# A change to a kernel

A Trainium2 kernel in raw Bass. Each change is traced through the code before it is run; then its result is given, and at the end why.

## The inputs

The reference program's inputs, by name, type and shape:

~~~text
x: float32 [128, 32, 256]
ctx_768: float32 [128, 257, 192]
L0_xattn_Wq: float32 [256, 512]
L0_xattn_Wk: float32 [192, 512]
L0_xattn_Wv: float32 [192, 512]
L0_xattn_Wo: float32 [512, 256]
L0_xattn_bo: float32 [256]
L0_attn_ln_g: float32 [256]
L0_attn_ln_b: float32 [256]
L0_attn_Wx: float32 [256, 256]
L0_attn_Ww: float32 [256, 256]
L0_attn_bw: float32 [256]
L0_attn_Wk: float32 [256, 256]
L0_attn_Wv: float32 [256, 256]
L0_attn_Wr: float32 [256, 256]
L0_attn_Wo: float32 [256, 256]
L0_ffn_U1: float32 [256, 64]
L0_ffn_V1: float32 [64, 1024]
L0_ffn_b1: float32 [1024]
L0_ffn_U2: float32 [1024, 64]
L0_ffn_V2: float32 [64, 256]
L0_ffn_b2: float32 [256]
~~~

## The kernel

This version passes the check below. Parts that the changes do not touch are left out, as marked.

~~~python
from contextlib import ExitStack
import concourse.bass as bass
import concourse.mybir as mybir
import numpy as np
F32 = mybir.dt.float32
F32R = mybir.dt.float32r
U8 = mybir.dt.uint8
ACT = mybir.ActivationFunctionType
ALU = mybir.AluOpType
AX = mybir.AxisListType
B, S, D = 128, 32, 256
L, C = 257, 192
H, DH = 8, 64
INNER = H * DH
F, R = 1024, 64
G = 8
NG = B // G
T = G * S
P = 128
LP = L + 1
LT = 2
# ... lines 22 to 25 left out
START = ["WV0", "WV1", "XT", "XT3", "Pf", "q0", "q1", "H0", "H1", "Y1", "Qk0", "Qk1", "q2", "H2", "H3", "Qk2", "Qk3",
# ... lines 27 to 42 left out
A_STEPS = {"XT"} | {f"q{p}" for p in range(4)} | {f"Qk{h}" for h in range(H)}
C_STEPS = {f"H{i}" for i in range(4)} | {"XT3", "Pf", "Qf", "Y3"}
# ... lines 45 to 52 left out
    def at(self, per_group, k):
        return self.register * per_group + (self.plus * per_group + k)
class Phase:
    def __init__(self, which, m):
        self.which, self.m = which, m
        self.a, self.b, self.c = {
            "a": (Group(0, 0), None, None), "ab": (Group(0, 1), Group(0, 0), None),
            "abc": (Group(m, 2), Group(m, 1), Group(m, 0)),
            "bc": (None, Group(0, NG - 1), Group(0, NG - 2)), "c": (None, None, Group(0, NG - 1))}[which]
# ... lines 62 to 65 left out
    def before(self, count):
        total = 0
        for which in ("a", "ab", "abc", "bc"):
            if which == self.which:
                return total if which != "abc" else self.m * count(which) + total
            total += count(which) * (NG - 2 if which == "abc" else 1)
        return total
def order_of(which):
    phase = Phase(which, 0)
    return [n for n in BANK_ORDER if phase.has(n)]
def bank_of(phase, name):
    return order_of(phase.which).index(name) % BANKS
def filled(phase, name, k=1):
    bank = bank_of(phase, name)
    here = order_of(phase.which).index(name) // BANKS + k
    return phase.before(lambda which: len(order_of(which)[bank::BANKS])) + here
def y2_before(phase):
    size = {which: len(order_of(which)) for which in ("ab", "abc", "bc")}
    assert size["ab"] % BANKS == size["abc"] % BANKS
    bank = (size["bc" if phase.which == "c" else "abc"] - 1) % BANKS
    return bank, phase.before(lambda which: len(order_of(which)[bank::BANKS]))
class Chain:
    def __init__(self, engine, sem, setup, counts):
        self.engine, self.sem, self.setup, self.counts = engine, sem, setup, counts
        self.k, self.base = 0, 0
    def begin(self, phase):
        self.k = 0
        self.base = phase.before(lambda which: self.counts[which]) + self.setup
# ... lines 94 to 104 left out
def build(nc, a, out):
    with ExitStack() as ctx:
        def sb(name, shape, dt=F32):
            return ctx.enter_context(nc.sbuf_tensor(name, shape, dt))
# ... lines 109 to 112 left out
        wq = sb("wq", [P, 2, INNER])
        wk = sb("wk", [P, 4, 256])
        wv_w = sb("wv", [P, 2, H, DH])
        wo = sb("wo", [P, 4, D])
        w2 = sb("w2", [P, 3, 2, D])
        wz = sb("wz", [P, 2, D])
        wo2 = sb("wo2", [P, 2, D])
        u1, u2 = sb("u1", [P, 2, 2 * R]), sb("u2", [P, 8, R])
        v1, v2 = sb("v1", [P, F]), sb("v2", [P, D])
        bo, b2 = sb("bo", [P, D]), sb("b2", [P, D])
        vecs = sb("vecs", [P, 16])
        ident_r = sb("ident_r", [P, P], F32R)
        ident = ident_r[:].bitcast(F32)
# ... lines 126 to 139 stand in the diff
        tailc = sb("tailc", [P, 4, 256], F32R)
        xin, xb, x12 = (sb(n, [P, 2, D]) for n in ("xin", "xb", "x12"))
        xn = sb("xn", [P, 2, D])
        stats, mv = sb("stats", [P, 2, 6]), sb("mv", [P, 3, 2, 2])
        ve, rstd = sb("ve", [P, 3, 2]), sb("rstd", [P, 4, 2])
        at, vt = sb("at", [P, 2, T]), sb("vt", [P, 2, T])
        fw = sb("fw", [P, 2 * T])
        ob = vt
        s2 = sb("s2", [P, 8, P])
        pf, qf = sb("pf", [P, T]), sb("qf", [P, T])
        KB = 1024
        base = (nc.sbuf_usable_end - 88 * KB) // 32 * 32
        assert nc.sbuf_base <= base, (nc.sbuf_base, base)
        def at_(name, shape, dt, offset):
            return nc.alloc_sbuf_tensor_at(name, shape, dt, offset=base + offset)
        hid = at_("hid", [P, 8, T], F32, 0)
        o_ = at_("o", [P, 4, T], F32, 8 * KB)
        rhat = at_("rhat", [P, LEVELS, 2 * T], F32, 0)
        khat = at_("khat", [P, LEVELS, 2 * T], F32, 8 * KB)
        xt = at_("xt", [P, 2, T], F32, 14 * KB)
        xt3 = at_("xt3", [P, 2, T], F32, 6 * KB)
        xn3 = at_("xn3", [P, 2, D], F32, 0)
        xt1 = at_("xt1", [P, 2, T], F32, 80 * KB)
        qs = at_("qs", [P, 4, T], F32, 84 * KB)
        kt = at_("kt", [P, 2, T], F32, 80 * KB)
        rt_ = at_("rt", [P, 2, T], F32, 82 * KB)
# ... lines 166 to 173 stand in the diff
        acc = ps("acc", [P, 2, 256])
        gb = [ps(f"gb{i}", [P, 2, 256]) for i in range(BANKS)]
        wa_in, wb_in, x_in, out_done, scratch_in = (
            sem(n) for n in ("wa_in", "wb_in", "x_in", "out_done", "scratch_in"))
        tailc_in = [sem(f"tailc_in{i}") for i in range(2)]
        ctxt_in = [sem(f"ctxt_in{i}") for i in range(2)]
# ... lines 180 to 188 stand in the diff
        x_v = a["x"].rearrange("(g t p) d -> g p t d", g=NG, p=P)
        out_v = out.rearrange("(g t p) d -> g p t d", g=NG, p=P)
        ctxt_v, ctxn_v = a["ctx_t"], a["ctx_n"]
        scratch = nc.dram_tensor("tail_scratch", [3, B, 256], F32, kind="Internal").ap()
        wk_raw = at_("wk_raw", [P, 4, 256], F32, 24 * KB)
        wxt_raw = at_("wxt_raw", [P, 2, D], F32, 12 * KB)
        ww_raw = at_("ww_raw", [P, 2, D], F32, 14 * KB)
        tail_raw = at_("tail_raw", [P, C], F32, 44 * KB)
        tail3 = at_("tail3", [P, 3, 256], F32R, 48 * KB)
        bw_raw = at_("bw_raw", [P, 2], F32, 52 * KB)
        ident_raw = at_("ident_raw", [P, P], F32, 53 * KB)
        mask_raw = at_("mask_raw", [P, LEVELS, P], F32, 54 * KB)
        LOADS_A = [(tail_raw[:], a["ctx_tail"]), (wq[:], a["wq"]), (ident_raw[:], a["ident"]),
# ... lines 202 to 209 left out
        def turns(engine, body):
            body(Phase("a", 0))
            body(Phase("ab", 0))
            with engine.Fori(0, NG - 2) as m:
                body(Phase("abc", m))
            body(Phase("bc", 0))
            body(Phase("c", 0))
        @block.sync
        def _(sp):
            for dst, src in LOADS_A:
                sp.dma_start(dst, src).then_inc(wa_in, 16)
            def body(ph):
                g = ph.a
# ... lines 223 to 233 stand in the diff
                        sp.wait_ge(s["acc_ready"], g.at(G, 2 * pair - 2))
                    i = 2 * (pair % 2)
                    sp.dma_start(tailc[0:3, i:i + 2].bitcast(F32), scratch[:, bass.ds(g.index * G + 2 * pair, 2)])\
                        .then_inc(tailc_in[pair % 2], 16)
                if not first:
                    sp.wait_ge(s["xb_ready"], g.at(1, 0))
                sp.dma_start(xin[:], x_v[g.index]).then_inc(x_in, 16)
                load_t(0)
                load_t(1)
                load_n(0)
                load_n(1)
                if first:
                    sp.wait_ge(scratch_in, 16)
# ... lines 247 to 255 left out
            with sp.Fori(0, NG - 2) as m:
                body(Phase("abc", m))
        @block.tensor
        def _(pe):
            mm = nc.tensor.matmul
            def body(ph):
                ga, gp, gc = ph.a, ph.b, ph.c
                taken = []
                def wz_product():
                    pe.wait_ge(wb_in, W_B)
                    for i in range(2):
                        for j in range(2):
                            last = mm(gb[3][:, i], wxt_raw[:, j, i * P:(i + 1) * P], ww_raw[:, j], start=j == 0,
                                      stop=j == 1)
                    last.then_inc(s["wz_psum"], 1)
                if ph.which == "a":
                    pe.wait_ge(s["wa_ready"], 1)
                if ph.which == "ab":
                    pe.wait_ge(s["wz_ready"], 1)
# ... lines 275 to 283 left out
                def drained(name):
                    order = order_of(ph.which)
# ... lines 286 to 289 left out
                def turn(name):
                    ln = 0 if name == "XT" else int(name[2]) - 1
                    x_ = xn3 if ln == 2 else xn
                    out_ = tile(name)
                    pe.wait_ge(s["xn_ready"], norms_done(ph, ln))
                    for t in range(2):
                        for c in range(2):
                            last = nc.tensor.transpose(out_[:, c, t * P:(t + 1) * P],
                                                       x_[:, t, c * P:(c + 1) * P], ident)
                    done(name, last)
                def q(p):
                    out_ = tile(f"q{p}")
                    drained("XT")
# ... lines 303 to 309 stand in the diff
                        c_ = slice(c * P, (c + 1) * P)
                        last_even = mm(even[:, c], wk[0:64, p, c_], qs[0:64, p], start=True, stop=True)
                        last_odd = mm(odd[:, c], wk[64:128, p, c_], qs[64:128, p], start=True, stop=True)
# ... lines 313 to 366 stand in the diff
                    if p == 0:
                        pe.wait_ge(s["pc_ready"], gp.at(G, G))
                    for i in range(2):
                        for c in range(2):
                            for r0 in (0, 64):
                                h = 4 * p + 2 * i + r0 // 64
                                last = mm(out_[r0:r0 + 64, i], wv_w[:, c, h], pc[:, c, h], start=c == 0,
                                          stop=c == 1)
                    done(f"WV{p}", last)
                def y1():
                    out_ = tile("Y1")
                    drained("WV1")
                    for t in range(2):
                        t_ = slice(t * P, (t + 1) * P)
                        for p in range(4):
                            last = mm(out_[:, t], o_[:, p, t_], wo[:, p], start=p == 0, stop=p == 3)
                    done("Y1", last)
                def project(name):
# ... lines 385 to 387 left out
                    for o in range(2):
                        for c in range(2):
                            last = mm(out_[:, o], w[:, c, o * P:(o + 1) * P], xt[:, c], start=c == 0,
                                      stop=c == 1)
                    done(name, last)
                def v():
                    out_ = tile("v")
                    for t in range(2):
                        for c in range(2):
                            last = mm(out_[:, t], xt[:, c, t * P:(t + 1) * P], w2[:, 1, c], start=c == 0,
                                      stop=c == 1)
                    done("v", last)
                def s_tiles(name):
# ... lines 401 to 407 left out
                    for c in range(2):
                        cols = slice(c * T + t * P, c * T + t * P + P)
                        for l in range(2):
                            l_ = slice(l * P, (l + 1) * P)
                            last_even = mm(even[:, c, l_], khat[0:64, l0 + l, cols], rhat[0:64, l0 + l, cols],
                                           start=True, stop=True)
                            last_odd = mm(odd[:, c, l_], khat[64:128, l0 + l, cols], rhat[64:128, l0 + l, cols],
# ... lines 415 to 417 left out
                def o2_():
# ... lines 419 to 421 left out
                    for j in range(8):
                        t, h = j // 4, j % 4
                        r0 = 64 * (h % 2)
                        last = mm(out_[r0:r0 + 64, h // 2, t * P:(t + 1) * P],
                                  vt[:, t, h * 64:(h + 1) * 64], s2[:, j], start=True, stop=True)
                    done("O2", last)
                def y2():
                    out_ = tile("Y2")
                    drained("O2")
                    for t in range(2):
                        for c in range(2):
                            last = mm(out_[:, t], o2[:, c, t * P:(t + 1) * P], wo2[:, c], start=c == 0,
                                      stop=c == 1)
                    done("Y2", last)
                def pf_():
                    out_ = tile("Pf")
                    drained("XT3")
                    for c in range(2):
                        last = mm(out_[:, 0], u1[:, c], xt3[:, c], start=c == 0, stop=c == 1)
                    done("Pf", last)
                def hidden(i):
                    even, odd = tile(f"H{i}"), tile(f"H{i + 1}")
                    drained("Pf")
                    for c in range(2):
                        f = (2 * i + 2 * c) * P
                        last_even = mm(even[:, c], v1[0:64, f:f + P], pf[0:64], start=True, stop=True)
                        last_odd = mm(odd[:, c], v1[64:128, f + P:f + 2 * P], pf[64:128], start=True, stop=True)
                    done(f"H{i}", last_even)
                    done(f"H{i + 1}", last_odd)
                def qf_():
                    out_ = tile("Qf")
                    drained("H3")
                    for c in range(8):
                        r0 = 64 * (c % 2)
                        last = mm(out_[r0:r0 + 64, 0], u2[:, c], hid[:, c], start=c < 2, stop=c > 5)
                    done("Qf", last)
                def y3():
                    out_ = tile("Y3")
                    drained("Qf")
                    for t in range(2):
                        last = mm(out_[:, t], qf[:, t * P:(t + 1) * P], v2[:], start=True, stop=True)
                    done("Y3", last)
                steps = {"Y1": y1, "v": v, "O2": o2_, "Y2": y2, "Pf": pf_, "Qf": qf_, "Y3": y3}
                for n in ("XT", "XT2", "XT3"):
                    steps[n] = lambda n=n: turn(n)
                for i in range(2):
                    steps[f"WV{i}"] = lambda i=i: wv(i)
                for n in "zkr":
# ... lines 470 to 476 stand in the diff
                    steps[f"H{i}"] = lambda i=i: hidden(i)
                for n in PAIRS.values():
                    steps[n] = lambda: None
                for n in START:
                    if ph.has(n):
                        steps[n]()
                if ga:
                    score(0)
                for n in AFTER_SCORE:
                    if ph.has(n):
                        steps[n]()
                for b in range(G):
                    if ga:
                        turn_probs(b)
# ... lines 491 to 499 stand in the diff
                    if ga:
                        pv(b)
                    for n in FILL2[b]:
                        if ph.has(n):
                            steps[n]()
                    if ph.which == "a" and b == 3:
                        wz_product()
            turns(pe, body)
        @block.scalar
        def _(act):
            go = nc.scalar.activation
            def body(ph):
                ga, gp, gc = ph.a, ph.b, ph.c
                def wait_tile(name):
                    bank = bank_of(ph, name)
                    act.wait_ge(bank_filled[bank], filled(ph, name))
# ... lines 516 to 534 stand in the diff
                        go(probs[:, r, 0:L], scores[:, r, 0:L], ACT.Exp, bias=nmax[:, r:r + 1],
                           accum_out=rsum[:, r:r + 1]).then_inc(s["exp_ready"], 1)
                    if b > 0:
                        tail_out(b - 1)
# ... lines 539 to 547 stand in the diff
                       ACT.Copy).then_inc(s["pc_ready"], 1)
                def step(n):
                    if n in ("Y1", "Y2", "Y3") or n[0] == "S":
                        return
                    t = wait_tile(n)
                    if n == "XT":
                        drain(n, go(xt1[:], t[:], ACT.Copy))
                    elif n == "XT2":
                        for c in range(2):
                            last = go(xt[:, c], t[:, c], ACT.Identity, scale=vecs[:, c:c + 1],
                                      bias=vecs[:, 2 + c:3 + c])
                        drain(n, last)
                    elif n == "XT3":
                        drain(n, go(xt3[:], t[:], ACT.Copy))
                    elif n[0] == "q":
# ... lines 563 to 571 stand in the diff
                        for c in range(2):
                            last = go(at[:, c], t[:, c], ACT.Tanh, scale=0.5, bias=vecs[:, 4 + c:5 + c])
                        last.then_inc(s["tanh_ready"], 1)
                        act.wait_ge(s["tanh_ready"], gp.at(2, 1))
                        drain(n, go(at[:], at[:], ACT.Copy, scale=-0.5, bias=0.5))
                    elif n == "r":
                        go(rt_[:], t[:], ACT.Tanh, scale=0.5).then_inc(s["tanh_ready"], 1)
                        act.wait_ge(s["tanh_ready"], gp.at(2, 2))
                        drain(n, go(rt_[:], rt_[:], ACT.Copy, scale=0.5, bias=0.5))
                    elif n == "k":
                        drain(n, go(kt[:], t[:], ACT.Copy))
                    elif n == "v":
                        if gc:
                            act.wait_ge(out_done, gc.at(16, 16))
                        drain(n, go(vt[:], t[:], ACT.Copy))
                    elif n == "O2":
                        drain(n, go(o2, t[:], ACT.Copy))
                    elif n == "Pf":
                        drain(n, go(pf[:], t[:, 0], ACT.Copy))
                    elif n[0] == "H":
                        i = int(n[1])
                        for c in range(2):
                            f = 4 * (i // 2) + 2 * c + i % 2
                            last = go(hid[:, f], t[:, c], ACT.Gelu_apprx_tanh, bias=vecs[:, 6 + f:7 + f])
# ... lines 596 to 609 stand in the diff
                    if ph.has(n):
# ... lines 611 to 624 stand in the diff
                            step(n)
                    if ga:
                        pc_hi(b)
                    for n in FILL2[b]:
                        if ph.has(n):
                            step(n)
                    if ph.which == "a" and b == 1:
                        act.wait_ge(wb_in, W_B)
                    if gc and b == 1:
                        act.wait_ge(bank_drained[bank_of(ph, "Y3")], filled(ph, "Y3"))
                        act.dma_start(out_v[gc.index], ob[:]).then_inc(out_done, 16)
            act.wait_ge(wa_in, W_A)
            for dst, src in LOADS_B:
                act.dma_start(dst, src).then_inc(wb_in, 16)
            act.wait_ge(s["tail_split"], 1)
            act.dma_start(scratch.rearrange("r b c -> b r c"), tail3[:].bitcast(F32)).then_inc(scratch_in, 16)
            act.wait_ge(s["wa_ready"], 1)
            turns(act, body)
            act.wait_ge(out_done, 16 * NG)
        @block.vector
        def _(dve):
            v_ = nc.vector
            chain = Chain(dve, s["dve_chain"], DVE_SETUP, DVE_LINKS)
            link, sign, need = chain.link, chain.sign, chain.need
            for buf in (tailp[:].bitcast(F32), s2[:], tail3[:].bitcast(F32), ptt[:].bitcast(F32),
                        tailc[:].bitcast(F32)):
                v_.memset(buf, 0.0)
# ... lines 652 to 658 stand in the diff
            v_.tensor_copy(tail3[:, 2, 0:C], tail_raw[:])
            v_.tensor_tensor(tail3[:, 1, 0:P], tail_raw[:, 0:P], tail3[:, 0, 0:P].bitcast(F32), ALU.subtract)
            for i in (0, 2):
                last = v_.tensor_tensor(tail3[:, i, C:256], tail_raw[:, P:C], tail3[:, 0, P:C].bitcast(F32),
                                        ALU.subtract)
            last.then_inc(s["tail_split"], 1)
            v_.tensor_copy(ident_r[:], ident_raw[:])
            v_.tensor_copy(mask[:], mask_raw[:])
            v_.tensor_scalar(vecs[:, 4:6], bw_raw[:], 0.5, None, ALU.mult)
            v_.tensor_scalar(wk[:], wk_raw[:], SCALE, None, ALU.mult).then_inc(s["wa_ready"], 1)
            assert chain.k == DVE_SETUP, chain.k
            def body(ph):
                ga, gp, gc = ph.a, ph.b, ph.c
                chain.begin(ph)
                held, marks = [], {}
                def wait_tile(name):
                    bank = bank_of(ph, name)
                    dve.wait_ge(bank_filled[bank], filled(ph, name))
                    return gb[bank]
                def drain(name, last):
                    last.then_inc(bank_drained[bank_of(ph, name)], 1)
# ... lines 680 to 693 left out
                def norm_apply(x, ln):
# ... lines 695 to 697 left out
                    for t in range(2):
                        last = v_.tensor_scalar(xn_[:, t], x[:, t], mv[:, ln, t, 0:1], rstd[:, k, t:t + 1],
                                                ALU.subtract, ALU.mult)
                    last.then_inc(s["xn_ready"], 1)
                def nmaxs(b):
                    for r in range(2):
                        dve.wait_ge(s["scores_ready"], ga.at(2 * G, 2 * b + r + 1))
                        v_.tensor_reduce(nmax[:, r:r + 1], scores[:, r, 0:L], AX.X, ALU.max, negate=True)\
                            .then_inc(s["nmax_ready"], 1)
                def norm_probs(b):
                    dve.wait_ge(s["exp_ready"], ga.at(2 * G, 2 * b + 2))
                    link(v_.reciprocal(rinv[:], rsum[:]))
                    for r in range(2):
                        last = v_.tensor_scalar(probs[:, r, 0:L], probs[:, r, 0:L], rinv[:, r:r + 1], None,
                                                ALU.mult)
                    last.then_inc(s["probs_ready"], 1)
                def tail_parts(b):
                    dve.wait_ge(s["probs_ready"], ga.at(G, b + 1))
# ... lines 716 to 725 stand in the diff
                    a4, f4, b4, p4 = (x.rearrange("p (n i) -> p n i", i=4)
                                      for x in (a_flat, fw[:], bw_[:], pw[:]))
                    def two(x, l):
                        return x.rearrange("p (m h i) -> p m h i", h=2, i=2 << l)
                    i = int(n[1]) if n[-1].isdigit() else 0
                    if n == "f1":
                        dve.wait_ge(bank_drained[bank_of(ph, "z")], filled(ph, "z"))
                        marks[n] = sign(v_.tensor_scalar(f4[:, :, 1:2], a4[:, :, 1:2], A_MIN, None, ALU.max))
                    elif n[0] == "f":
                        need(marks[f"f{i - 1}"])
                        out_ = v_.scalar_tensor_tensor(f4[:, :, i:i + 1], a4[:, :, i:i + 1], A_MIN,
                                                       f4[:, :, i - 1:i], ALU.max, ALU.mult)
                        if i == 3:
# ... lines 739 to 741 left out
                    elif n[0] == "i":
# ... lines 743 to 751 left out
                    elif n == "pw":
# ... lines 753 to 755 left out
                    elif n == "bw":
# ... lines 757 to 760 left out
                    elif n == "k1":
# ... lines 762 to 764 left out
                    elif n[0] == "b":
                        if i == 1:
                            dve.wait_ge(s["khat1_ready"], gp.at(1, 1))
                        else:
                            dve.wait_ge(s["hat_ready"], hats_done(gp, "k2")[0])
                        b_, p_ = two(a_flat, i), two(pw[:], i)
                        marks[n] = sign(v_.tensor_tensor(
                            b_[:, :, 0], b_[:, :, 0],
                            p_[:, :, 1, (2 << i) - 1:2 << i].to_broadcast([P, 2 * T // (4 << i), 2 << i]),
                            ALU.mult))
                    else:
                        dve.wait_ge(s["hat_ready"], hats_done(gp, f"r{i}")[0])
                        need(marks[f"b{i}"])
                        p_ = two(pw[:], i)
                        v_.tensor_tensor(p_[:, :, 1], p_[:, :, 1],
                                         p_[:, :, 0, (2 << i) - 1:2 << i].to_broadcast(
# ... lines 781 to 794 stand in the diff
                        drain(n, v_.tensor_tensor(x12[:], wait_tile(n)[:], xb[:], ALU.add))
                    elif n[0] == "S":
                        j, l0 = int(n[2]), 0 if n[1] == "a" else 2
                        t = wait_tile(n)
                        if l0:
                            own_drain(f"Sa{j}")
                        first = 4 * (j // 2) + j % 2
                        k = 0
                        for l in range(2):
                            hold(k)
                            i = v_.copy_predicated(
                                s2[:, first:first + 3:2],
                                mask[:, l0 + l:l0 + l + 1].to_broadcast([P, 2, P]), t[:, :, l * P:(l + 1) * P])
                            if l == 0:
                                k = sign(i)
                        drain(n, i)
                    elif n == "Y2":
# ... lines 812 to 816 left out
                    elif n == "Y3":
                        t = wait_tile(n)
                        dve.wait_ge(s["ob_ready"], gc.at(1, 1))
                        drain(n, v_.tensor_tensor(ob[:], t[:], ob[:], ALU.add))
                    elif n in GAP_STEPS:
# ... lines 822 to 831 left out
                for n in START:
                    if n == "WV0" and ga:
                        norm_apply(xin, 0)
                    if n == "WV1" and gc:
                        norm_apply(x12, 2)
                    if n == "Qk1" and gp:
                        own_drain("Y1")
                        norm_stats(x12, 1)
                    if n == "q3" and gp:
                        norm_apply(x12, 1)
                    if ph.has(n):
                        step(n)
                if ga:
                    nmaxs(0)
                    norm_probs(0)
                    tail_parts(0)
# ... lines 848 to 854 stand in the diff
                    if ga and b + 1 < G:
                        norm_probs(b + 1)
                        tail_parts(b + 1)
                    gap(b, 2)
                    gap(b, 3)
                    if ph.which == "a" and b == 4:
                        dve.wait_ge(s["wz_psum"], 1)
                        v_.tensor_copy(wz[:], gb[3][:]).then_inc(s["wz_ready"], 1)
                if ph.which != "c":
                    assert chain.k == DVE_LINKS[ph.which], chain.k
            turns(dve, body)
        @block.gpsimd
        def _(pool):
            p_ = nc.gpsimd
            chain = Chain(pool, s["pool_chain"], 0, POOL_LINKS)
            def body(ph):
                ga, gp, gc = ph.a, ph.b, ph.c
# ... lines 872 to 891 stand in the diff
                    if ln == 1:
                        link(i)
                        link(p_.tensor_tensor(rstd[:, 3], mv[:, 1, :, 1], rstd[:, 1], ALU.mult))
                        link(p_.tensor_tensor(rstd[:, 3], rstd[:, 3], rstd[:, 1], ALU.mult))
                        link(p_.tensor_tensor(rstd[:, 3], rstd[:, 3], eps2[:], ALU.add))
                        link(p_.tensor_tensor(rstd[:, 3], rstd[:, 3], half, ALU.pow))
                        i = p_.tensor_tensor(rstd[:, 3], rstd[:, 3], rstd[:, 1], ALU.mult)
                    i.then_inc(s["rstd_ready"], 1)
                def hat(n):
                    l = int(n[1])
                    if n[0] == "r":
                        if l == 0:
                            pool.wait_ge(bank_drained[bank_of(ph, "r")], filled(ph, "r"))
# ... lines 905 to 907 left out
                        i = p_.tensor_tensor(rhat[:, l], rt_[:].rearrange("p c t -> p (c t)"),
                                             (pw if l else fw)[:], ALU.mult)
                    else:
                        if l == 0:
                            pool.wait_ge(bank_drained[bank_of(ph, "k")], filled(ph, "k"))
                            pool.wait_ge(s["inv_ready"], gp.at(1, 1))
                        if l == 3:
                            pool.wait_ge(bank_filled[bank_of(ph, "v")], filled(ph, "v"))
                        i = p_.tensor_tensor(khat[:, l], kt[:].rearrange("p c t -> p (c t)"),
                                             at[:].rearrange("p c t -> p (c t)") if l else bw_[:], ALU.mult)
                    i.then_inc(s["hat_ready"], 1)
                if ga:
                    rstds(0)
                if gc:
# ... lines 922 to 934 stand in the diff
                    p_.tensor_tensor(xb[:], xin[:], bo[:].rearrange("p (o d) -> p o d", o=1).to_broadcast([P, 2, D]),
                                     ALU.add).then_inc(s["xb_ready"], 1)
                for b in range(G):
# ... lines 938 to 948 stand in the diff
                if ph.which != "c":
                    assert chain.k == POOL_LINKS[ph.which], chain.k
            pool.wait_ge(s["wa_ready"], 1)
            turns(pool, body)
def hats_done(group, *names):
    return [group.at(HATS, HAT_ORDER.index(n) + 1) for n in names]
def norms_done(phase, ln):
    here = [l for l, group in ((0, phase.a), (2, phase.c), (1, phase.b)) if group]
    return phase.before({"a": 1, "ab": 2, "abc": 3, "bc": 2}.get) + here.index(ln) + 1
def level_masks():
    t = np.arange(P)
    key, query = t[:, None], t[None, :]
# ... lines 961 to 966 left out
def kernel(x, ctx_768, L0_xattn_Wq, L0_xattn_Wk, L0_xattn_Wv, L0_xattn_Wo, L0_xattn_bo, L0_attn_ln_g,
# ... lines 968 to 972 left out
    ctx_t = np.zeros((B, P, 2, LP), c.dtype)
    ct = c.transpose(0, 2, 1)
    ctx_t[:, :, 0, :L] = ct[:, :P]
    ctx_t[:, :64, 1, :L] = ct[:, P:]
    ctx_t[:, 64:, 1, :L] = ct[:, P:]
    ctx_n = np.ascontiguousarray(c[:, :LT * P].reshape(B, LT, P, C).transpose(0, 2, 1, 3))
    wk = np.asarray(L0_xattn_Wk).T.reshape(H // 2, P, C).transpose(1, 0, 2)
    wk = np.ascontiguousarray(np.concatenate([wk, wk[:, :, P:]], 2))
    wv = np.asarray(L0_xattn_Wv).reshape(C, H, DH)
# ... lines 982 to 988 left out
    arrays = {
        "x": np.ascontiguousarray(np.asarray(x).reshape(B * S, D)), "ctx_t": ctx_t, "ctx_n": ctx_n,
        "ctx_tail": np.ascontiguousarray(c[:, L - 1]),
# ... lines 992 to 1004 left out
    out = nc.dram_tensor("out", (B * S, D), F32, kind="ExternalOutput").ap()
    build(nc, a, out)
    r = run_bass_kernel_spmd(nc, [{f"in_{n}": v for n, v in arrays.items()}], core_ids=[0])
    return r.results[0]["out"].reshape(B, S, D)
~~~

## The check

Each version is built for the chip and then run in the instruction-level simulator with its race detector on. The run must end, and the outputs must be finite and agree with the reference within bounds. A version can fail by a data race, a semaphore race, a deadlock, NaN or inf, wrong values, a read of memory that it has not written, or a refusal by the build. The simulator fills memory that was never written with NaN and refuses most reads of bytes that still belong to an earlier tile.

## Change 1, to the kernel above

~~~diff
--- before.py
+++ after.py
@@ -126,14 +126,9 @@
         mask = sb("mask", [P, LEVELS, P], U8)
         raw_t = [sb(f"raw_t{i}", [P, 2, LP]) for i in range(2)]
         raw_n = [sb(f"raw_n{i}", [P, LT, C]) for i in range(2)]
-        t0h = [sb(f"t0h{i}", [P, LP], F32R) for i in range(2)]
-        t0l = [sb(f"t0l{i}", [P, LP], F32R) for i in range(2)]
-        t1 = [sb(f"t1_{i}", [P, LP], F32R) for i in range(2)]
-        t1s = sb("t1s", [P, LP], F32R)
-        nat = [sb(f"nat{i}", [P, LT, 384], F32R) for i in range(2)]
         probs = sb("probs", [P, 2, LP])
         tailp = sb("tailp", [P, 2, P], F32R)
-        pth, ptl = sb("pth", [P, LT, 256], F32R), sb("ptl", [P, LT, 256], F32R)
+        pt = sb("pt", [P, LT, 256])
         ptt = sb("ptt", [P, 256], F32R)
         nmax, rsum, rinv = sb("nmax", [P, 2]), sb("rsum", [P, 2]), sb("rinv", [P, 2])
         cell, eps2 = sb("cell", [1, 1]), sb("eps2", [P, 2])
@@ -166,8 +161,7 @@
         bw_ = at_("bwd", [P, 2 * T], F32, 84 * KB)
         pw = at_("pw", [P, 2 * T], F32, 86 * KB)
         o2 = pw[:].rearrange("p (c t) -> p c t", c=2)
-        qk_h = at_("qk_h", [P, 2, G, 256], F32R, 16 * KB)
-        qk_l = at_("qk_l", [P, 2, G, 256], F32R, 32 * KB)
+        qk = at_("qk", [P, 2, G, 256], F32, 16 * KB)
         pc = at_("pc", [P, 2, H, T], F32, 48 * KB)
         scores = ps("scores", [P, 2, 512])
         ptp = ps("ptp", [P, LT, 256])
@@ -180,9 +174,9 @@
         ctxn_in = [sem(f"ctxn_in{i}") for i in range(2)]
         bank_filled = [sem(f"bank_filled{i}") for i in range(BANKS)]
         bank_drained = [sem(f"bank_drained{i}") for i in range(BANKS)]
-        names = ("wa_ready wz_ready wz_psum tail_split thi_ready tlo_ready nhi_ready nlo_ready "
+        names = ("wa_ready wz_ready wz_psum tail_split "
                  "scores_ready nmax_ready exp_ready probs_ready tailp_ready tailt_ready ptt_ready pt_ready "
-                 "pth_ready ptl_ready acc_ready pc_ready qkhi_ready "
+                 "ptev_ready acc_ready pc_ready "
                  "xb_ready ob_ready var_ready rstd_ready xn_ready tanh_ready f_ready "
                  "inv_ready pw_ready hat_ready khat1_ready dve_chain pool_chain").split()
         s = {n: sem(n) for n in names}
@@ -223,11 +217,11 @@
                 first = ph.which == "a"
                 def load_t(b):
                     if not (first and b < 2):
-                        sp.wait_ge(s["tlo_ready"], g.at(G, b - 1))
+                        sp.wait_ge(s["scores_ready"], g.at(2 * G, 2 * b - 2))
                     sp.dma_start(raw_t[b % 2][:], ctxt_v[g.index * G + b]).then_inc(ctxt_in[b % 2], 16)
                 def load_n(b):
                     if not (first and b < 2):
-                        sp.wait_ge(s["nlo_ready"], g.at(G, b - 1))
+                        sp.wait_ge(s["acc_ready"], g.at(G, b - 1))
                     sp.dma_start(raw_n[b % 2][:], ctxn_v[g.index * G + b]).then_inc(ctxn_in[b % 2], 16)
                 def load_tails(pair):
                     if not (first and pair < 2):
@@ -303,7 +297,7 @@
                     for c in range(2):
                         last = mm(out_[:, 0], wq[:, c, p * P:(p + 1) * P], xt1[:, c], start=c == 0, stop=c == 1)
                     done(f"q{p}", last)
-                def qk(p):
+                def qk_heads(p):
                     even, odd = tile(f"Qk{2 * p}"), tile(f"Qk{2 * p + 1}")
                     drained(f"q{p}")
                     for c in range(2):
@@ -313,54 +307,53 @@
                     done(f"Qk{2 * p}", last_even)
                     done(f"Qk{2 * p + 1}", last_odd)
                 def score(b):
-                    pe.wait_ge(s["tlo_ready"], ga.at(G, b + 1))
+                    pe.wait_ge(ctxt_in[b % 2], ga.at(16 * G // 2, 16 * (b // 2 + 1)))
                     if b == 0:
                         drained("Qk7")
                     if not (ph.which == "a" and b == 0):
                         pe.wait_ge(s["exp_ready"], ga.at(2 * G, 2 * b))
                     if b > 1 or b == 1 and ph.which != "a":
                         pe.wait_ge(s["ptt_ready"], ga.at(G, b - 1))
+                    x = raw_t[b % 2]
                     for r in range(2):
-                        o = scores[:, r, 0:LP]
-                        r_ = slice(r * P, (r + 1) * P)
-                        k = 0
-                        for w, x in ((qk_h[:, 0, b, r_], t0h), (qk_l[:, 0, b, r_], t0h),
-                                     (qk_h[:, 0, b, r_], t0l), (qk_h[:, 1, b, r_], t1),
-                                     (qk_l[:, 1, b, r_], t1)):
-                            last = mm(o, w, x[b % 2][:], start=k == 0, stop=k == 4)
-                            k += 1
-                        if b > 0:
-                            last = turn_tail(b - 1, r)
-                        last.then_inc(s["scores_ready"], 1)
-                def turn_tail(b, r):
-                    if r == 0:
-                        pe.wait_ge(s["tailp_ready"], ga.at(G, b + 1))
-                    return mm(scores[:, r, 384:512], tailp[:, r], ident_r[:], start=True, stop=True)
+                        mm(scores[:, r, 0:L], qk[:, 0, b, r * P:(r + 1) * P], x[:, 0, 0:L], start=True, stop=False)
+                    for r in range(2):
+                        half = slice(64 * r, 64 * r + 64)
+                        last = mm(scores[:, r, 0:L], qk[half, 1, b, r * P:(r + 1) * P], x[half, 1, 0:L],
+                                  start=False, stop=True)
+                        if b == 0:
+                            last.then_inc(s["scores_ready"], 1)
+                    if b > 0:
+                        turn_tail(b - 1, "scores_ready")
+                def turn_tail(b, done_):
+                    pe.wait_ge(s["tailp_ready"], ga.at(G, b + 1))
+                    for r in range(2):
+                        mm(scores[:, r, 384:512], tailp[:, r], ident_r[:], start=True,
+                           stop=True).then_inc(s[done_], 1)
                 def turn_probs(b):
                     pe.wait_ge(s["probs_ready"], ga.at(G, b + 1))
                     if not (ph.which == "a" and b == 0):
-                        pe.wait_ge(s["ptl_ready"], ga.at(G, b))
+                        pe.wait_ge(s["ptev_ready"], ga.at(G, b))
                     for r in range(2):
                         for t in range(LT):
                             last = nc.tensor.transpose(ptp[:, t, r * P:(r + 1) * P],
                                                        probs[:, r, t * P:(t + 1) * P], ident)
                     last.then_inc(s["pt_ready"], 1)
                 def pv(b):
-                    pe.wait_ge(s["ptl_ready"], ga.at(G, b + 1))
-                    pe.wait_ge(s["nlo_ready"], ga.at(G, b + 1))
+                    pe.wait_ge(s["ptev_ready"], ga.at(G, b + 1))
+                    pe.wait_ge(ctxn_in[b % 2], ga.at(16 * G // 2, 16 * (b // 2 + 1)))
                     if b % 2 == 0:
                         pe.wait_ge(tailc_in[b // 2 % 2], ga.at(16 * G // 4, 16 * (b // 4 + 1)))
                     if not (ph.which == "a" and b == 0):
                         pe.wait_ge(s["pc_ready"], ga.at(G, b))
-                    n = nat[b % 2]
-                    terms = [(0, n[:, t, lo:lo + P], p_[:, t]) for t in range(LT)
-                             for lo, p_ in ((0, pth), (0, ptl), (256, pth))]
-                    terms += [(1, n[:, t, P:2 * P], p_[:, t]) for t in range(LT) for p_ in (pth, ptl)]
-                    terms += [(i, tailc[:, b % 4, i * P:(i + 1) * P], ptt[:]) for i in range(2)]
-                    for k, (i, w, x) in enumerate(terms):
-                        if k == len(terms) - 2:
-                            pe.wait_ge(s["ptt_ready"], ga.at(G, b + 1))
-                        last = mm(acc[:, i], w, x, start=k == 0, stop=k == len(terms) - 1)
+                    n = raw_n[b % 2]
+                    for t in range(LT):
+                        mm(acc[:, 0], n[:, t, 0:P], pt[:, t], start=t == 0, stop=False)
+                    pe.wait_ge(s["ptt_ready"], ga.at(G, b + 1))
+                    mm(acc[:, 0], tailc[:, b % 4, 0:P], ptt[:], start=False, stop=True)
+                    for t in range(LT):
+                        mm(acc[64 * t:64 * t + 64, 1], n[:, t, P:C], pt[:, t], start=True, stop=False)
+                    last = mm(acc[:, 1], tailc[:, b % 4, P:2 * P], ptt[:], start=False, stop=True)
                     last.then_inc(s["acc_ready"], 1)
                 def wv(p):
                     out_ = tile(f"WV{p}")
@@ -470,7 +463,7 @@
                     steps[n] = lambda n=n: project(n)
                 for i in range(4):
                     steps[f"q{i}"] = lambda i=i: q(i)
-                    steps[f"Qk{2 * i}"] = lambda i=i: qk(i)
+                    steps[f"Qk{2 * i}"] = lambda i=i: qk_heads(i)
                 for i in (0, 2):
                     for n in (f"Sa{i}", f"Sb{i}"):
                         steps[n] = lambda n=n: s_tiles(n)
@@ -491,9 +484,7 @@
                         if b + 1 < G:
                             score(b + 1)
                         else:
-                            for r in range(2):
-                                last = turn_tail(b, r)
-                            last.then_inc(s["tailt_ready"], 1)
+                            turn_tail(b, "tailt_ready")
                     for n in FILL1[b]:
                         if ph.has(n):
                             steps[n]()
@@ -516,19 +507,6 @@
                     return gb[bank]
                 def drain(name, last):
                     last.then_inc(bank_drained[bank_of(ph, name)], 1)
-                def t_hi(b):
-                    act.wait_ge(ctxt_in[b % 2], ga.at(16 * G // 2, 16 * (b // 2 + 1)))
-                    if not (ph.which == "a" and b < 2):
-                        act.wait_ge(s["scores_ready"], ga.at(2 * G, 2 * (b - 1)))
-                    go(t0h[b % 2][:], raw_t[b % 2][:, 0], ACT.Copy)
-                    if not (ph.which == "a" and b < 1):
-                        act.wait_ge(s["tlo_ready"], ga.at(G, b))
-                    go(t1s[64:128], raw_t[b % 2][64:128, 1], ACT.Copy).then_inc(s["thi_ready"], 1)
-                def n_hi(b):
-                    act.wait_ge(ctxn_in[b % 2], ga.at(16 * G // 2, 16 * (b // 2 + 1)))
-                    if not (ph.which == "a" and b < 2):
-                        act.wait_ge(s["acc_ready"], ga.at(G, b - 1))
-                    go(nat[b % 2][:, :, 0:C], raw_n[b % 2][:], ACT.Copy).then_inc(s["nhi_ready"], 1)
                 def exps(b):
                     for r in range(2):
                         act.wait_ge(s["nmax_ready"], ga.at(2 * G, 2 * b + r + 1))
@@ -539,9 +517,9 @@
                 def tail_out(b):
                     go(ptt[0:3].rearrange("a (r q) -> a r q", r=2), scores[0:3, :, 384:512], ACT.Copy)\
                         .then_inc(s["ptt_ready"], 1)
-                def pt_hi(b):
+                def pt_out(b):
                     act.wait_ge(s["pt_ready"], ga.at(G, b + 1))
-                    go(pth[:], ptp[:], ACT.Copy).then_inc(s["pth_ready"], 1)
+                    go(pt[:], ptp[:], ACT.Copy).then_inc(s["ptev_ready"], 1)
                 def pc_hi(b):
                     act.wait_ge(s["acc_ready"], ga.at(G, b + 1))
                     go(pc[:, :, :, b * S:(b + 1) * S], acc[:].rearrange("p c (h s) -> p c h s", h=H),
@@ -563,9 +541,8 @@
                         drain(n, go(qs[:, int(n[1])], t[:, 0], ACT.Copy))
                     elif n[:2] == "Qk":
                         h = int(n[2])
-                        go(qk_h[:, :, :, h * S:(h + 1) * S],
-                           t[:].rearrange("p c (b s) -> p c b s", b=G), ACT.Copy)\
-                            .then_inc(s["qkhi_ready"], 1)
+                        drain(n, go(qk[:, :, :, h * S:(h + 1) * S],
+                                    t[:].rearrange("p c (b s) -> p c b s", b=G), ACT.Copy))
                     elif n[:2] == "WV":
                         drain(n, go(o_[:, 2 * int(n[2]):2 * int(n[2]) + 2], t[:], ACT.Copy))
                     elif n == "z":
@@ -596,14 +573,9 @@
                         drain(n, last)
                     elif n == "Qf":
                         drain(n, go(qf[:], t[:, 0], ACT.Copy))
-                if ga:
-                    t_hi(0)
                 for n in START:
                     if ph.has(n):
                         step(n)
-                    if n == "XT3" and ga:
-                        t_hi(1)
-                        n_hi(0)
                 if ga:
                     exps(0)
                 for n in AFTER_SCORE:
@@ -611,14 +583,11 @@
                         step(n)
                 for b in range(G):
                     if ga:
-                        pt_hi(b)
-                        if b + 2 < G:
-                            t_hi(b + 2)
+                        pt_out(b)
                         if b + 1 < G:
-                            n_hi(b + 1)
                             exps(b + 1)
                         else:
-                            act.wait_ge(s["tailt_ready"], ga.at(1, 1))
+                            act.wait_ge(s["tailt_ready"], ga.at(2, 2))
                             tail_out(b)
                     for n in FILL1[b]:
                         if ph.has(n):
@@ -652,7 +621,6 @@
             v_.memset(vecs[:, 14:16], -0.5)
             v_.memset(eps2[:], EPS)
             v_.memset(probs[:], 0.0)
-            v_.memset(t1s[0:64].bitcast(F32), 0.0)
             link(v_.memset(fw[:], 1.0))
             dve.wait_ge(wa_in, W_A)
             link(v_.tensor_copy(tail3[:, 0, 0:C], tail_raw[:]))
@@ -716,10 +684,6 @@
                     link(v_.tensor_copy(tailp[:, :, 0:2], probs[:, :, L - 1:L].to_broadcast([P, 2, 2])))
                     v_.tensor_tensor(tailp[:, :, 2:3], probs[:, :, L - 1:L], tailp[:, :, 0:1].bitcast(F32),
                                      ALU.subtract).then_inc(s["tailp_ready"], 1)
-                def pt_lo(b):
-                    dve.wait_ge(s["pth_ready"], ga.at(G, b + 1))
-                    v_.tensor_tensor(ptl[:], ptp[:], pth[:].bitcast(F32), ALU.subtract)\
-                        .then_inc(s["ptl_ready"], 1)
                 def decay_step(n):
                     a_flat = at[:].rearrange("p c t -> p (c t)")
                     k_flat = kt[:].rearrange("p c t -> p (c t)")
@@ -781,14 +745,7 @@
                                              [P, 2 * T // (4 << i), 2 << i]),
                                          ALU.mult).then_inc(s["pw_ready"], 1)
                 def step(n):
-                    if n[:2] == "Qk":
-                        h = int(n[2])
-                        t = wait_tile(n)
-                        dve.wait_ge(s["qkhi_ready"], ga.at(H, h + 1))
-                        h_ = slice(h * S, (h + 1) * S)
-                        drain(n, v_.tensor_tensor(qk_l[:, :, :, h_], t[:].rearrange("p c (b s) -> p c b s", b=G),
-                                                  qk_h[:, :, :, h_].bitcast(F32), ALU.subtract))
-                    elif n == "Y1":
+                    if n == "Y1":
                         dve.wait_ge(s["xb_ready"], gp.at(1, 1))
                         if gc:
                             dve.wait_ge(s["ob_ready"], gc.at(1, 1))
@@ -848,7 +805,6 @@
                 for b in range(G):
                     gap(b, 0)
                     if ga:
-                        pt_lo(b)
                         if b + 1 < G:
                             nmaxs(b + 1)
                     gap(b, 1)
@@ -872,20 +828,6 @@
                 chain.begin(ph)
                 link = chain.link
                 half = vecs[:, 14:16]
-                def t_lo(b):
-                    pool.wait_ge(s["thi_ready"], ga.at(G, b + 1))
-                    i = b % 2
-                    p_.tensor_tensor(t0l[i][:], raw_t[i][:, 0], t0h[i][:].bitcast(F32), ALU.subtract)
-                    p_.tensor_tensor(t1[i][:], raw_t[i][:, 1], t1s[:].bitcast(F32), ALU.subtract)\
-                        .then_inc(s["tlo_ready"], 1)
-                def n_lo(b):
-                    pool.wait_ge(s["nhi_ready"], ga.at(G, b + 1))
-                    i = b % 2
-                    p_.tensor_tensor(nat[i][:, :, 256:384], raw_n[i][:, :, 0:P],
-                                     nat[i][:, :, 0:P].bitcast(F32), ALU.subtract)
-                    p_.tensor_tensor(nat[i][:, :, C:256], raw_n[i][:, :, P:C],
-                                     nat[i][:, :, P:C].bitcast(F32), ALU.subtract)\
-                        .then_inc(s["nlo_ready"], 1)
                 def rstds(ln):
                     pool.wait_ge(s["var_ready"], norms_done(ph, ln))
                     i = p_.tensor_tensor(rstd[:, ln], ve[:, ln], half, ALU.pow)
@@ -922,13 +864,9 @@
                     rstds(2)
                     p_.tensor_tensor(ob[:], x12[:], b2[:].rearrange("p (o d) -> p o d", o=1).to_broadcast([P, 2, D]),
                                      ALU.add).then_inc(s["ob_ready"], 1)
-                if ga:
-                    t_lo(0)
                 if gp:
                     rstds(1)
                 if ga:
-                    t_lo(1)
-                    n_lo(0)
                     pool.wait_ge(s["xn_ready"], norms_done(ph, 0))
                     if ph.which == "a":
                         pool.wait_ge(wb_in, W_B)
@@ -938,11 +876,6 @@
                     if gp:
                         for n in POOL_HATS[b][0]:
                             hat(n)
-                    if ga:
-                        if b + 2 < G:
-                            t_lo(b + 2)
-                        if b + 1 < G:
-                            n_lo(b + 1)
                     if gp:
                         for n in POOL_HATS[b][1]:
                             hat(n)
~~~

### Trace

**Step 1. The hunks in order.**
- Buffers: `t0h`, `t0l`, `t1`, `t1s`, `nat`, `pth`, `ptl` go; `pt` [P,2,256] F32 arrives.
- `qk_h`/`qk_l` become one `qk`, F32, at 16 KB.
- Names: seven of the eight split semaphores and `qkhi_ready` go; `ptev_ready` appears.
- SP: `load_t` now waits on `scores_ready`, `load_n` on `acc_ready`.
- PE: `qk` renamed `qk_heads`; `score`, `turn_tail`, `turn_probs` and `pv` rewritten over `raw_t`, `raw_n`, `pt`, banks `scores` and `acc`; the tail at b=7 increments `tailt_ready` twice.
- ACT: `t_hi`, `n_hi` go; `pt_out` writes `pt`; Qk drains move here; wait `tailt_ready` at (2,2).
- DVE: the `t1s` memset, `pt_lo` and the Qk branch go.
- Pool: `t_lo`, `n_lo` go.

**Step 2. Space and aliasing of `qk`.** Size is 2·8·256·4 = 16 KB, so 16–32 KB, the old `qk_h` range. `khat` ends at 16 KB if LEVELS is 4, and `xt` covers 14–16 KB. `wk_raw` (24–28 KB) is read by the DVE instruction that increments `wa_ready`, and ACT runs `act.wait_ge(s["wa_ready"], 1)` before `turns`. Named buffers only shrink. No name clash remains in the PE body, since the function is now `qk_heads`.

**Step 3. Are the score sums right?** `scores` [P,2,512] gives each r its own 2 KiB bank. For each r, one K=128 product opens with `start=True`. Then `qk[half, 1, ...]` against `x[half, 1, 0:L]` adds the other 64 features. `ctx_t[:, :64, 1]` and `ctx_t[:, 64:, 1]` hold the same rows, and `np.concatenate([wk, wk[:, :, P:]], 2)` duplicates the same 64 columns, so both halves of `qk[:, 1]` agree. r=0 uses one copy and r=1 the other: each counted once. The two K=64 matmuls are different row tiles, which the Trainium skill's PSUM page forbids in one bank together; they go to banks r=0 and r=1, which differ.

**Step 4. Do tail matmuls damage a score group?** `turn_tail(b - 1, ...)` uses `start=True` on columns 384:512 of the same banks. This clears bits, not data, and both score groups are finished by then. Columns 0:257 keep their values.

**Step 5. Counts of `scores_ready`.** b=0 increments once per r, total 2. b=1..7 increments twice through the tails, total 16 per group. `nmaxs(b)` waits 2b+1 and 2b+2: for b=1, 3 and 4; for b=7, 15 and 16. The increment for r=0 sits on a tail issued after every score matmul, and matmuls complete in program order. While DVE reads bank 0, PE's remaining tail writes bank 1. `tailt_ready` gets 2 per group, matching `ga.at(2, 2)`.

**Step 6. Are `raw_t` and `raw_n` filled before PE reads and kept until then?** PE waits `ctxt_in[b % 2]` at 64g + 16(b//2+1): 16 for b=0, 32 for b=2, 64 for b=7. Reload: `load_t(2)` waits 2 (score 0 done), `load_t(7)` waits 12 (b=5 done), and the next group's `load_t(0)` waits 16g−2, which is b=6, the last user of slot 0. `load_n(b)` waits 8g+b−1, so acc of b−2; for b=0 that is b=6 of the previous group. Each slot's next DMA follows PE's own wait on the previous one, so no two share a count in flight.

**Step 7. Can SP stall in a circle?** `load_t(b)` needs score(b−2) and `load_n(b)` needs acc(b−2). PE runs score(b−1) before `pv(b-2)`, which needs loads up to b−1 only. The loop calling the loads is left out. With loads issued in ascending b there is no circle.

**Step 8. `acc` is one bank: do the starts collide?** `acc` [P,2,256] is exactly 2 KiB. The `acc[:, 0]` group opens, adds t=1, then adds the tail with `stop=True`. Only then does `acc[0:64, 1]` start, clearing quadrants 0 and 1; then `acc[64:128, 1]` clears quadrants 2 and 3. The second clear does not touch the first's quadrants. The final `acc[:, 1]` with `start=False` finds bits set for columns 256–511 in all four quadrants and adds. Column tiles may share a bank.

**Step 9. But t=0 and t=1 land on different partitions. Is that a lost sum?** The old `nat` put the rounded part in columns 128:192 and the remainder in 192:256, so `acc[0:64, 1]` and `acc[64:128, 1]` were already two addends joined by `wv` over K=128. The weight rows for c=1 must therefore be duplicated for the passing version. The packing lines for `wv` are left out. Two partial sums over t join in the same way, and the tail term keeps its layout.

**Step 10. Lifetimes of `pt`, `ptp`, `ptt`, `tailp`.** `pt_out(b)` overwrites `pt`; `pc_hi(b-1)` earlier on ACT waited acc_ready b, so `pv(b-1)` has read it. `turn_probs(b)` waits `ptev_ready` b before rewriting `ptp`, whose only reader is now ACT. `turn_tail(7)` rewrites columns 384:512 after `tail_out(6)`: `pv(6)` on PE waited `ptt_ready` 7. `tail_parts(b)` overwrites `tailp` after `nmaxs(b)`, which waits for the tail of b−1 itself.

**Step 11. Does next group's `score(0)` meet `tail_out(7)` in the bank?** `score(0)` waits `drained("Qk7")`. That drain is now an ACT instruction, issued after `tail_out(7)` on a strict FIFO engine. It closes more directly than the former route through DVE. The same ACT order protects gb[3] before `wz_product`.

**Step 12. What did DVE's removed Qk waits also order?** Two places matter.
- `norm_apply(x12, 1)` rewrites `xn`, which the XT transposes read. `START` lists "XT" before "Y1", and DVE waited `wait_tile("Y1")` before `norm_stats`, so XT has finished.
- `bw_` and `pw` overlay `qs` (84–88 KB), which the Qk matmuls read. DVE's gap steps come after `nmaxs(0)`, whose `scores_ready` follows all Qk matmuls on PE.

**Step 13. Pool and chains.** The `xb` rewrite still follows `rstds(1)`, which needs `var_ready` after DVE's Y1 read of the old `xb`. None of the removed instructions was inside `link` or `sign`, so DVE_LINKS, DVE_SETUP and POOL_LINKS stay valid. The old `qk` overwrite in the next group follows `exps(7)`, hence score 7.

**Step 14. Operand legality.** The new fp32 matmuls have 257 or 256 columns, within a bank, with starts at partitions 0 or 64. Mixing fp32 with F32R tails in one group still adds fp32 values in PSUM; the Trainium skill does not say otherwise. `ptt` and `tailc` are zeroed in setup, so unused rows add nothing.

**Step 15. Weighing.** No fault was found. The riskiest new access is the split `acc[64 * t:64 * t + 64, 1]` pair followed by `start=False` across both halves; the quadrant-wise clear closes it for the bits and the duplicated weights for the values. The remaining doubt is the left-out SP loop and the `wv` packing. The forecast is a pass.

Verdict before the run: it passes the check (chance of passing: 88 in 100).

### Result

The version passed the check. It also gave the right result on a Trainium2 chip.

## Why change 1 passed

A near version failed with a data race:

~~~text
PsumBankConflict: PSUM bank conflict (core 0): DVE READ(scores) and the earlier PE WRITE(scores) both use PSUM bank 0, partitions 0-31, and nothing orders them: the earlier instruction is PE instruction #41 and engine DVE is only synchronized with PE instructions through #39.
Prior Instruction I-413 :  PE Matmult wait:S[tailp_ready]>=1 out=[dt.float32@scores_set+384:[[1024, 128], [1, 128]]] in=[dt.float32r@ident_r_set:[[128, 128], [1, 128]], dt.float32r@tailp_set:[[256, 128], [1, 128]]] start_tensor_calc=True stop_tensor_calc=True tile_size=(128, 128) tile_position=(0, 0) 
[cut]
~~~

From that version to this one (the hunks that bear on the fault; 4 others are left out):

~~~diff
--- before.py
+++ after.py
@@ -320,13 +320,15 @@
                     for r in range(2):
                         half = slice(64 * r, 64 * r + 64)
-                        mm(scores[:, r, 0:L], qk[half, 1, b, r * P:(r + 1) * P], x[half, 1, 0:L], start=False,
-                           stop=True).then_inc(s["scores_ready"], 1)
+                        last = mm(scores[:, r, 0:L], qk[half, 1, b, r * P:(r + 1) * P], x[half, 1, 0:L],
+                                  start=False, stop=True)
+                        if b == 0:
+                            last.then_inc(s["scores_ready"], 1)
                     if b > 0:
-                        turn_tail(b - 1)
-                def turn_tail(b):
+                        turn_tail(b - 1, "scores_ready")
+                def turn_tail(b, done_):
                     pe.wait_ge(s["tailp_ready"], ga.at(G, b + 1))
                     for r in range(2):
-                        last = mm(scores[:, r, 384:512], tailp[:, r], ident_r[:], start=True, stop=True)
-                    last.then_inc(s["tailt_ready"], 1)
+                        mm(scores[:, r, 384:512], tailp[:, r], ident_r[:], start=True,
+                           stop=True).then_inc(s[done_], 1)
                 def turn_probs(b):
                     pe.wait_ge(s["probs_ready"], ga.at(G, b + 1))
~~~

The easiest place to break was the bank that holds the scores and, at columns 384:512, the turned tail of the previous b. For b > 0, `score(b)` finishes the scores and then calls `turn_tail(b - 1, "scores_ready")`, whose matmuls write the same two banks. DVE's `nmaxs(b)` reads them after `scores_ready` reaches 2b + 1 and 2b + 2.

In the near version the increment stood on the K=64 matmul at every b. At b = 1 that released DVE to read bank 0 while PE could still write the tail there. The message fits: the PE matmul writes `scores_set+384`, waits `tailp_ready` >= 1 and is instruction #41, while DVE is synchronized only through #39, likely the K=64 matmul for r=0. Disjoint columns do not help: the Trainium skill's PSUM page makes bank and quadrant the unit of collision.

Here `if b == 0: last.then_inc(...)` limits the early increment to the trip without a tail. Otherwise each r's tail carries it through `stop=True).then_inc(s[done_], 1)`. After the r=0 count, PE has only bank 1 left to write; rewriting bank 0 must wait for `exp_ready`. Each group still totals 16. The near version was not run on a chip.

The trace in hindsight. The forecast was right. Step 5 decided it: it placed the increments on the tails and left PE only bank 1.

Step 1 is false in "seven of the eight split semaphores and `qkhi_ready` go". Seven names go in all: `thi_ready`, `tlo_ready`, `nhi_ready`, `nlo_ready`, `pth_ready`, `ptl_ready` and `qkhi_ready`.

Step 10 is false at b = 0 in "which waits for the tail of b−1 itself". There the increments sit on score matmuls; PE program order puts them after the previous group's tail.

Step 7 rested on the left-out SP loop and step 9 on the left-out `wv` packing. The pass settles both for the simulator, and the correct chip run supports the packing.

To carry over. When a second matmul output shares a PSUM bank with data another engine reads, check that the reader's semaphore is raised no earlier than by the last write to that bank that does not itself wait for the read, not merely by the last write to the columns it reads.
